# A change to a kernel

A Trainium2 kernel in raw Bass. Each change is traced through the code before it is run; then its result is given, and at the end why.

## The inputs

From the reference program:

~~~python
kernel_name = 'mk_metaformer_d1_conv_nchw512_r4_1ee51f'
~~~

The reference program's inputs, by name, type and shape:

~~~text
x: float32 [16, 128, 16, 16]
L0_conv_w_pw1: float32 [256, 128]
L0_conv_w_pw2: float32 [128, 256]
L0_conv_star_scale: float32 [1]
L0_conv_star_bias: float32 [1]
L0_conv_rw_fc1_w: float32 [64, 128, 1, 1]
L0_conv_rw_fc1_b: float32 [64]
L0_conv_rw_conv_w: float32 [64, 64, 1, 1]
L0_conv_rw_conv_b: float32 [64]
L0_conv_rw_fc2_w: float32 [1024, 64, 1, 1]
L0_conv_rw_fc2_b: float32 [1024]
L0_conv_sp_fc1_w: float32 [64, 128, 3, 3]
L0_conv_sp_fc1_b: float32 [64]
L0_conv_sp_fc2_w: float32 [1024, 64, 3, 3]
L0_conv_sp_fc2_b: float32 [1024]
L0_conv_complex_weights: float32 [16, 9, 4, 2]
L0_conv_spatial_weights: float32 [16, 16, 4]
L0_ffn_gate_w: float32 [8, 128]
L0_ffn_w1: float32 [8, 384, 128]
L0_ffn_w3: float32 [8, 384, 128]
L0_ffn_w2: float32 [8, 128, 384]
~~~

## The kernel

This version passes the check below. Parts that the changes do not touch are left out, as marked.

~~~python
from contextlib import ExitStack
import numpy as np
import concourse.bass as bass
from concourse import mybir
ALU = mybir.AluOpType
ACT = mybir.ActivationFunctionType
AX = mybir.AxisListType
F32 = mybir.dt.float32
F32R = mybir.dt.float32r
I32 = mybir.dt.int32
U32 = mybir.dt.uint32
ds = bass.ds
P = 128
DIM = 128
MED = 2 * DIM
NF = 4
SIZE = 16
FS = SIZE // 2 + 1
PIX = SIZE * SIZE
BATCH = 16
PAIRS = BATCH // 2
HALF = 64
TAPS = 9
PAD = SIZE + 2
NTOK = BATCH * PIX
TILES = NTOK // P
E = 8
HID = 384
HC = HID // P
SLOT_TILES = 2 * TILES + E
BUFS = 8
AHEAD = 5
LN_C_EPS = 1e-6
LN_T_EPS = 1e-5
def fourier_tables():
    h = np.arange(8)[:, None]
    w = np.arange(16)[None, :]
    forward = np.zeros((2, P, P), np.float64)
    inverse = np.zeros((2, P, P), np.float64)
    sel = np.zeros((2, 2, SIZE * FS, 2, P), np.float64)
    def at(ky, kx):
        return (ky % SIZE) * FS + kx
    for par in range(2):
        kys = range(par, SIZE, 2)
        full = [(ky, kx) for ky in kys for kx in range(1, 8)]
        full += [(ky, kx) for ky in kys if 0 < ky < 8 for kx in (0, 8)]
        real = [(ky, kx) for ky in kys if ky in (0, 8) for kx in (0, 8)]
        assert 2 * len(full) + len(real) == P
        for n, (ky, kx) in enumerate(full):
            th = (2 * np.pi / SIZE) * (ky * h + kx * w)
            re, im = n, n + 64
            forward[par, :, re] = np.cos(th).ravel()
            forward[par, :, im] = -np.sin(th).ravel()
            inverse[par, re] = 2 * np.cos(th).ravel() / PIX
            inverse[par, im] = -2 * np.sin(th).ravel() / PIX
            if kx in (0, 8):
                terms = [(at(ky, kx), 0.5, 0.5), (at(-ky, kx), 0.5, -0.5)]
            else:
                terms = [(at(ky, kx), 1.0, 1.0)]
            for b, cr, ci in terms:
                sel[0, 0, b, par, re] += cr
                sel[0, 0, b, par, im] += cr
                sel[1, 1, b, par, re] -= ci
                sel[1, 1, b, par, im] += ci
        for n, (ky, kx) in enumerate(real):
            row = (len(full) + n) if n < 2 else (64 + len(full) + n - 2)
            cs = np.cos((2 * np.pi / SIZE) * (ky * h + kx * w)).ravel()
            forward[par, :, row] = cs
            inverse[par, row] = cs / PIX
            sel[0, 0, at(ky, kx), par, row] = 1.0
    inverse = np.concatenate([inverse, inverse * np.array([1.0, -1.0])[:, None, None]], axis=2)
    sel = sel.transpose(2, 0, 1, 3, 4).reshape(SIZE * FS, 2, 4, P)
    return (forward.transpose(1, 0, 2).astype(np.float32), inverse.transpose(1, 0, 2).astype(np.float32),
            np.ascontiguousarray(sel.astype(np.float32)))
def wait_done(eng, sem, count):
    if isinstance(count, int) and count <= 0:
        return
    eng.wait_ge(sem, count)
def wait_apart(eng, sem, count):
    if not isinstance(count, int):
        count = eng.to_reg(count)
        eng.wait_ge(sem, 1)
    wait_done(eng, sem, count)
def pair_loop(eng, step):
    step(0, 0)
    step(1, 1)
    with eng.Fori(1, PAIRS // 2 - 1) as n:
        for u in range(2):
            step(n * 2 + u, u)
    step(PAIRS - 2, 0)
    step(PAIRS - 1, 1)
def filter_loop(eng, step):
    for i in range(3):
        step(i, i % 2)
    with eng.Fori(1, PAIRS // 2 - 1) as n:
        for k in range(2):
            step(n * 2 + 1 + k, 1 - k)
    step(PAIRS - 1, 1)
# ... lines 99 to 106 left out
def first(i):
    return isinstance(i, int) and i == 0
def last(i, n):
    return isinstance(i, int) and i == n - 1
def deferred(i):
    return isinstance(i, int) and i >= PAIRS - 2
def flat(ap):
    return ap.rearrange("p a n -> p (a n)")
def metaformer(nc, io):
    with ExitStack() as ctx:
        def sb(name, shape, dt=F32):
            return ctx.enter_context(nc.sbuf_tensor(name, shape, dt))
        tn_dram = nc.dram_tensor("tn_dram", (NTOK, DIM), F32).ap()
        y_dram = nc.dram_tensor("y_dram", (2 * NTOK + SLOT_TILES * P, DIM), F32).ap()
        ident = sb("ident", [P, P])
        fwd = sb("fwd", [P, 2, P])
        inv = sb("inv", [P, 2, PIX])
        sp1 = sb("sp1", [P, TAPS, HALF])
        rw1 = sb("rw1", [P, HALF])
        rwc = sb("rwc", [P, P])
        sp1_b = sb("sp1_b", [P, 1])
        rw1_b = sb("rw1_b", [P, 1])
        rwc_b = sb("rwc_b", [P, 1])
        route_b = sb("route_b", [P, 2 * NF * 2])
        wp1 = sb("wp1", [P, MED])
        wp2 = sb("wp2", [P, 2, DIM])
        star_s = sb("star_s", [P, 1])
        star_b = sb("star_b", [P, 1])
        gate = sb("gate", [P, P])
        cw_a = sb("cw_a", [P, NF, 2])
        cw_b = sb("cw_b", [SIZE * FS - P, NF, 2])
        coef = sb("coef", [P, 6, P], F32R)
        coef_hl = sb("coef_hl", [NF, 2, 4 * P + PIX], F32R)
        sw_rows = sb("sw_rows", [NF, PIX])
# ... lines 141 to 144 left out
        T = sb("T", [P, TILES, DIM])
# ... lines 146 to 156 left out
        s_all = sb("s_all", [P, PAIRS, SIZE, SIZE])
# ... lines 158 to 168 left out
        RS = sb("RS", [P, 2, 2, PAIRS, P], F32R)
# ... lines 170 to 172 left out
        spec = sb("spec", [P, 2, PAIRS, 512])
# ... lines 174 to 177 left out
        with nc.sbuf_tensor("star", [P, 2, PAIRS, 512], F32) as star, nc.sbuf_tensor("buf", [P, 8, 512], F32) as buf:
            pass
        w_lo = sb("w_lo", [P, 8192], F32R)
        w3_hi = sb("w3_hi", [P, E * HID], F32R)
        xgt_hl = sb("xgt_hl", [P, 2, 2, P], F32R)
        relu_x, sq_x = buf[:, 0:2, :], buf[:, 2:4, :]
        fold = [[buf[:, 4 + 2 * u + e, :] for e in range(2)] for u in range(2)]
        vt_c = [[buf[:, 2 * u + m, :] for m in range(2)] for u in range(2)]
        tnt = [buf[:, 4, :], buf[:, 5, :]]
        sp2 = shared[:, 0:5 * NF * MED].rearrange("p (t n) -> p t n", t=5)
        sel = s_all[:, 0:4].rearrange("p (a b) c d -> p a (b c d)", a=2)
        sel_b = s_all[0:SIZE * FS - P, 4:8].rearrange("p (a b) c d -> p a (b c d)", a=2)
        def area(tensor, first_col):
            at = [first_col]
            def take(n):
                a = tensor[:, at[0]:at[0] + n]
                at[0] += n
                assert at[0] <= tensor.shape[1]
                return a
            return take
        vb = area(shared[:, :], 0)
# ... lines 199 to 222 left out
        silu, hid, hidt = ([ff(HID), ff(HID)] for _ in range(3))
        w1_hl = (RS[:].rearrange("p c g b m -> p (c g b m)")[:, 0:E * HID], w_lo[:, 0:E * HID])
        w3_hl = (w3_hi[:, :], w_lo[:, E * HID:2 * E * HID])
        cc = area(star_area, 0)
        ya, yb = ([cc(512) for _ in range(4)] for _ in range(2))
        bank = [ctx.enter_context(nc.psum_tensor(f"bank{n}", [P, 512], F32)) for n in range(8)]
        ps_tr, ps_r, ps_pw, ps_x, ps_conv = bank[0], bank[1], bank[2:4], bank[4:6], bank[6:8]
        ps_w, ps_v, ps_y = bank[0:3], (bank[3:5], bank[5:7]), bank[7]
        ps_tot, ps_rank, ps_idx = bank[0], bank[1], bank[2]
        p_x, p_y, p_h1, p_h3, p_ht = bank[0], bank[1], bank[2:4], bank[4:6], bank[6:8]
        S = {n: ctx.enter_context(nc.semaphore(n)) for n in (
            "consts_in tab_in x_in0 x_in1 x_in2 x_in3 route_in w1_in w3_in w2_in w_hi w_lo pad_zero coef_zero mhalf_set coef_ps "
            "coef_hi coef_lo coef_in a_stats a_aggr a_eps a_rstd a_norm a_tr a_xc a_xp a_pw a_conv a_rw1 a_relu_s "
            "a_relu_r a_rw2 a_rsum a_rows a_relu a_sq a_star a_fold a_dft a_spec r_cols r_full r_taps r_mm "
            "r_log r_max r_sub r_exp r_sum r_rec r_norm r_tr r_hi r_lo r_rows b_w b_sw b_p b_cross b_u b_y "
            "b_vt b_vts b_w2 b_t b_stats b_aggr b_eps b_rstd b_norm b_tn0 b_tn1 b_tr b_tnt "
            "b_gate b_logit q_iota q_tri q_dve q_ready q_exp_done q_count q_ranks q_oh_ready q_oh_used q_idx_done "
            "q_tables g_idx s_idx f_tr f_xh f_xt f_h f_silu f_act f_ht f_hts f_y f_ys "
            "c_in0 c_in1 c_in2 c_in3 rs_zero k_zero w_zero r_cat c_sum c_done out_sent").split()}
        S.update({f"{n}{b}": ctx.enter_context(nc.semaphore(f"{n}{b}")) for n in ("g_x", "y_out") for b in range(BUFS)})
        def star_at(j, i):
            return flat(star[:, j, ds(i, 1), :])
        def spec_at(lo, hi, e, i):
            return flat(spec[lo:hi, e, ds(i, 1), :])
        def tokens(i):
            return T[:, ds(i * 4, 4), :]
        def routing_rows(eng, kind):
            eng.wait_ge(S["r_hi"], 1)
            eng.wait_ge(S["r_lo"], 1)
            eng.wait_ge(S["rs_zero"], 1)
            for r in range(4):
                row = 16 * (1 - kind) + 4 * r
                eng.dma_start(RS[row:row + 4].rearrange("f c g b m -> f (c g b) m").bitcast(F32),
                              r_hl[:, r % 2, kind, :].bitcast(F32)).then_inc(S["r_rows"], 16)
        block = ctx.enter_context(nc.Block())
        @block.sync
        def _(sp):
            x_tiles = io["x"].rearrange("(t p) c -> p t c", p=P)
            for c in range(4):
                sp.dma_start(T[:, 8 * c:8 * c + 8, :], x_tiles[:, 8 * c:8 * c + 8, :]).then_inc(S[f"x_in{c}"], 16)
                if c == 0:
                    for dst, name in ((ident, "ident"), (wp1, "wp1"), (sp1, "sp1"), (rw1, "rw1"), (fwd, "fwd")):
                        sp.dma_start(dst[:], io[name]).then_inc(S["consts_in"], 16)
                    for g in range(2):
                        for dst, name in ((sp1_b, "sp1_b"), (rw1_b, "rw1_b"), (rwc_b, "rwc_b")):
                            sp.dma_start(dst[HALF * g:HALF * g + HALF], io[name]).then_inc(S["consts_in"], 16)
                    sp.wait_ge(S["w_zero"], 3)
                    for g in range(2):
                        sp.dma_start(rwc[HALF * g:HALF * g + HALF, HALF * g:HALF * g + HALF], io["rwc"])\
                            .then_inc(S["consts_in"], 16)
                    for dst, name in ((star_s, "star_s"), (star_b, "star_b")):
                        sp.dma_start(dst[:, :], io[name].partition_broadcast(P)).then_inc(S["consts_in"], 16)
            for dst, name in ((inv, "inv"), (wp2, "wp2"), (route_b, "route_b"),
                              (sw_rows, "sw_rows"), (cw_a, "cw_a"), (cw_b, "cw_b")):
                sp.dma_start(dst[:], io[name]).then_inc(S["tab_in"], 16)
            sp.dma_start(gate[:, 0:E], io["gate"]).then_inc(S["tab_in"], 16)
            sp.dma_start(sel, io["sel_a"]).then_inc(S["tab_in"], 16)
            sp.dma_start(sel_b, io["sel_b"]).then_inc(S["tab_in"], 16)
            sp.dma_start(sp2[0:HALF, 0:5], io["sp2_even"]).then_inc(S["route_in"], 16)
            sp.dma_start(sp2[HALF:P, 0:4], io["sp2_odd"]).then_inc(S["route_in"], 16)
            for g in range(2):
                sp.dma_start(rw2[HALF * g:HALF * g + HALF], io["rw2"]).then_inc(S["route_in"], 16)
            sp.wait_ge(S["coef_zero"], 1)
            sp.wait_ge(S["coef_hi"], 2)
            sp.wait_ge(S["coef_lo"], 2)
            for r in range(4):
                sp.dma_start(coef[4 * r:4 * r + 4, 0:4, :].bitcast(F32), coef_hl[:, r // 2, 0:4 * P].rearrange(
                    "f (c k) -> f c k", c=4).bitcast(F32)).then_inc(S["coef_in"], 16)
                sp.dma_start(coef[16 + 4 * r:20 + 4 * r, 4:6, :].bitcast(F32), coef_hl[:, r // 2, 4 * P:4 * P + PIX].rearrange(
                    "f (c k) -> f c k", c=2).bitcast(F32)).then_inc(S["coef_in"], 16)
            routing_rows(sp, 0)
            def store_tn(i, u):
                sp.wait_ge(S["b_norm"], i + 1)
                sp.dma_start(tn_dram[ds(i * (4 * P), 4 * P), :].rearrange("(q p) d -> p q d", p=P),
                             xn[:, u, :, :]).then_inc(S[f"b_tn{u}"], 16)
            pair_loop(sp, store_tn)
            sp.wait_ge(S["b_u"], 2 * PAIRS)
            sp.dma_start(w1s, io["w1"]).then_inc(S["w1_in"], 16)
            sp.dma_start(w3s, io["w3"]).then_inc(S["w3_in"], 16)
            sp.wait_ge(S["b_cross"], 2 * PAIRS)
            sp.dma_start(w2s, io["w2"]).then_inc(S["w2_in"], 16)
            for b in range(BUFS):
                sp.wait_ge(S[f"y_out{b}"], 16 * (SLOT_TILES // BUFS))
            y_tok = y_dram[0:2 * NTOK, :].rearrange("(k t p) d -> k p t d", k=2, p=P)
            for i in range(PAIRS):
                u = i % 4
                wait_done(sp, S["c_done"], i - 3)
                sp.dma_start(ya[u].rearrange("p (t d) -> p t d", t=4), y_tok[0, :, 4 * i:4 * i + 4, :])\
                    .then_inc(S[f"c_in{u}"], 16)
                sp.dma_start(yb[u].rearrange("p (t d) -> p t d", t=4), y_tok[1, :, 4 * i:4 * i + 4, :])\
                    .then_inc(S[f"c_in{u}"], 16)
        @block.gpsimd
        def _(pool):
            pool.memset(rwc[:, :], 0.0).then_inc(S["w_zero"], 1)
            pool.memset(gate[:, :], 0.0).then_inc(S["w_zero"], 1)
            pool.memset(sp2[:, 4], 0.0).then_inc(S["w_zero"], 1)
            pool.memset(mhalf[:, :], -0.5).then_inc(S["mhalf_set"], 1)
            pool.memset(xp[:].rearrange("p u g a b -> p (u g a b)"), 0.0).then_inc(S["pad_zero"], 1)
            pool.memset(coef[:].rearrange("p c k -> p (c k)").bitcast(F32), 0.0).then_inc(S["coef_zero"], 1)
            pool.memset(ones[:, :], 1.0).then_inc(S["q_tri"], 1)
            pool.memset(tri[:, :], 1.0).then_inc(S["q_tri"], 1)
# ... lines 324 to 328 left out
            pool.memset(rw_k[:, :], 0.0).then_inc(S["k_zero"], 1)
            pool.wait_ge(S["mhalf_set"], 1)
            def inv_std(aggr, added, done, eps, i, u):
                wait_apart(pool, S[aggr], i + 1)
                pool.tensor_scalar(var_eps[:, u, :], mv[:, u, :, 1], eps, None, ALU.add).then_inc(S[added], 1)
                wait_apart(pool, S[added], i + 1)
                pool.tensor_tensor(rstd[:, u, :], var_eps[:, u, :], mhalf[:, :], ALU.pow).then_inc(S[done], 1)
            def border(i, u):
                wait_apart(pool, S["a_xc"], i + 1)
                wait_done(pool, S["a_conv"], i - 1)
                pool.tensor_copy(xp[:, u, :, 1:SIZE + 1, 1:SIZE + 1],
                                 xc[:, u, :].rearrange("p (g a b) -> p g a b", g=2, a=SIZE)).then_inc(S["a_xp"], 1)
            def fold_rows(i, u):
                pool.wait_ge(S["a_star"], i * 2 + 2)
                wait_done(pool, S["a_dft"], i * 2 - 2)
                pool.tensor_tensor(fold[u][0], star_at(0, i), star_at(1, i), ALU.add).then_inc(S["a_fold"], 1)
                pool.tensor_tensor(fold[u][1], star_at(0, i), star_at(1, i), ALU.subtract)\
                    .then_inc(S["a_fold"], 1)
            def phase_a(i, u):
                if not last(i, PAIRS):
                    inv_std("a_aggr", "a_eps", "a_rstd", LN_C_EPS, i + 1, 1 - u)
                if not deferred(i):
                    fold_rows(i, u)
                if not last(i, PAIRS):
                    border(i + 1, 1 - u)
            inv_std("a_aggr", "a_eps", "a_rstd", LN_C_EPS, 0, 0)
            pool.wait_ge(S["pad_zero"], 1)
            border(0, 0)
            pair_loop(pool, phase_a)
            fold_rows(PAIRS - 2, 0)
            fold_rows(PAIRS - 1, 1)
            def spatial(i, u):
                for j in range(2):
                    pool.wait_ge(S["b_sw"], i * 2 + j + 1)
                    wait_done(pool, S["b_vt"], i * 2 - 2)
                    pool.tensor_tensor(u_c[u][j], star_at(j, i), sw_c[j], ALU.mult).then_inc(S["b_u"], 1)
            def spectral(i, u):
                for e in range(2):
                    pool.wait_ge(S["b_cross"], i * 2 + e + 1)
                    wait_done(pool, S["b_vt"], i * 2 - 2)
                    pool.tensor_tensor(y_c[u][e], prod[e], cross[e], ALU.add).then_inc(S["b_y"], 1)
# ... lines 370 to 391 left out
            for n, (w, hl) in enumerate(((w1s, w1_hl), (w3s, w3_hl))):
                pool.wait_ge(S["w_hi"], n + 1)
                pool.tensor_tensor(hl[1], w, hl[0].bitcast(F32), ALU.subtract).then_inc(S["w_lo"], 1)
            pool.wait_ge(S["q_tables"], 1)
            for u in range(2):
# ... lines 397 to 405 left out
            def scatter(j, b):
                wait_apart(pool, S["f_ys"], j + 1)
                quad, col = b // 4, b % 4
                if col == 0:
                    pool.tensor_copy(idx_s[quad][:, :], idx_scatter[:, ds(j, 4)]).then_inc(S["s_idx"], 4)
                    wait_apart(pool, S["s_idx"], j + 4)
                pool.indirect_dma_start(y_dram, bass.IndirectOffsetOnAxis(ap=idx_s[quad][:, col:col + 1], axis=0),
                                        yo[b], None).then_inc(S[f"y_out{b}"], 16)
            for b in range(AHEAD):
                gather(b, b)
            def step(j, b):
                if not isinstance(j, int) or j + AHEAD < SLOT_TILES:
                    gather(j + AHEAD, (b + AHEAD) % BUFS)
                if not isinstance(j, int) or j >= 2:
                    scatter(j - 2, (b - 2) % BUFS)
            tile_loop(pool, step)
            scatter(SLOT_TILES - 2, BUFS - 2)
            scatter(SLOT_TILES - 1, BUFS - 1)
        @block.scalar
        def _(act):
            act.wait_ge(S["coef_ps"], 1)
            act.activation(coef_hl[:, 0, 0:4 * P], ps_conv[1][0:NF, :], ACT.Copy).then_inc(S["coef_hi"], 1)
            act.activation(coef_hl[:, 0, 4 * P:4 * P + PIX], sw_rows[:, :], ACT.Copy).then_inc(S["coef_hi"], 1)
            act.wait_ge(S["consts_in"], 16 * 15)
            def image(i, u):
                act.wait_ge(S["a_tr"], i + 1)
                wait_done(act, S["a_rw1"], i - 1)
                wait_done(act, S["a_xp"], i - 1)
                act.activation(xc[:, u, :], ps_tr[:, :], ACT.Copy).then_inc(S["a_xc"], 1)
            def star_relu(i):
                for j in range(2):
                    act.wait_ge(S["a_pw"], i * 2 + j + 1)
                    wait_done(act, S["a_sq"], i * 2 + j - 1)
                    act.activation(relu_x[:, j, :], ps_pw[j][:, :], ACT.Relu).then_inc(S["a_relu"], 1)
            def star_square(i):
                for j in range(2):
                    act.wait_ge(S["a_relu"], i * 2 + j + 1)
                    wait_done(act, S["a_star"], i * 2 + j - 1)
                    act.activation(sq_x[:, j, :], relu_x[:, j, :], ACT.Square).then_inc(S["a_sq"], 1)
            def phase_a(i, u):
                if not deferred(i):
                    star_relu(i)
                    star_square(i)
                act.wait_ge(S["a_conv"], i + 1)
                act.activation(s_all[:, ds(i, 1), :, :].rearrange("p o a b -> p (o a b)"), ps_conv[u][:, 0:PIX],
                               ACT.Relu, bias=sp1_b[:, 0:1]).then_inc(S["a_relu_s"], 1)
                act.wait_ge(S["a_rw1"], i + 1)
                act.activation(r1[:, :], ps_r[:, 0:PIX], ACT.Relu, bias=rw1_b[:, 0:1]).then_inc(S["a_relu_r"], 1)
                if not last(i, PAIRS):
                    image(i + 1, 1 - u)
                act.wait_ge(S["a_rw2"], i + 1)
                act.activation(r2[:, :], ps_r[:, 0:PIX], ACT.Relu, bias=rwc_b[:, 0:1],
                               accum_out=rsum[:, ds(i, 1)]).then_inc(S["a_rsum"], 1)
            image(0, 0)
            pair_loop(act, phase_a)
            star_relu(PAIRS - 2)
            star_square(PAIRS - 2)
            act.wait_ge(S["r_sub"], 1)
            lg_flat = lg[:].rearrange("p s f c b -> p (s f c b)")
            act.activation(lg_flat, lg_flat, ACT.Exp).then_inc(S["r_exp"], 1)
            star_relu(PAIRS - 1)
            act.wait_ge(S["r_tr"], 1)
            act.activation(r_hl[:, 0, :, :].rearrange("p s m -> p (s m)"), ps_tr[:, 0:2 * P], ACT.Copy)\
                .then_inc(S["r_hi"], 1)
            star_square(PAIRS - 1)
            routing_rows(act, 1)
            def spatial(i):
                for j in range(2):
                    act.wait_ge(S["b_w"], i * 6 + j + 1)
                    wait_done(act, S["b_u"], i * 2 + j - 1)
                    act.activation(sw_c[j], ps_w[j][:, :], ACT.Copy).then_inc(S["b_sw"], 1)
            def branch_copy(i, u, m):
                act.wait_ge(S["b_vt"], i * 2 + m + 1)
                wait_done(act, S["b_w2"], i - 1)
                act.activation(vt_c[u][m], ps_v[u][m][:, :], ACT.Copy).then_inc(S["b_vts"], 1)
            def gate_copy(i, u):
                act.wait_ge(S["b_tr"], i + 1)
                wait_done(act, S["b_gate"], i - 1)
                act.activation(tnt[u], ps_v[1 - u][0][:, :], ACT.Copy).then_inc(S["b_tnt"], 1)
            def phase_b(i, u):
                if not last(i, PAIRS):
# ... lines 487 to 497 left out
            for n, (w_in, w, hl) in enumerate((("w1_in", w1s, w1_hl), ("w3_in", w3s, w3_hl))):
# ... lines 499 to 501 left out
                else:
                    act.wait_ge(S["b_gate"], PAIRS)
                act.activation(hl[0], w, ACT.Copy).then_inc(S["w_hi"], 1)
            def x_high(j, u):
                act.wait_ge(S["f_tr"], j + 1)
                wait_done(act, S["f_h"], j - 1)
                act.activation(xgt[u][0], p_x[:, 0:P], ACT.Copy).then_inc(S["f_xh"], 1)
            def hidden_copy(j, u):
                act.wait_ge(S["f_ht"], j + 1)
                wait_done(act, S["f_y"], j - 1)
                act.activation(hidt[u], p_ht[u][:, 0:HID], ACT.Copy).then_inc(S["f_hts"], 1)
            def step(j, u):
                if not last(j, SLOT_TILES):
# ... lines 515 to 521 left out
            tile_loop(act, lambda j, b: step(j, b % 2))
            hidden_copy(SLOT_TILES - 1, 1)
            out_tiles = io["out"].rearrange("(t p) d -> p t d", p=P)
            for i in range(PAIRS):
                act.wait_ge(S["c_done"], i + 1)
                act.dma_start(out_tiles[:, 4 * i:4 * i + 4, :], T[:, 4 * i:4 * i + 4, :]).then_inc(S["out_sent"], 16)
            act.wait_ge(S["out_sent"], 16 * PAIRS)
        @block.tensor
        def _(pe):
            pe.wait_ge(S["tab_in"], 16 * 9)
            n = 0
            for part in range(2):
                for cw, table in ((cw_a, sel), (cw_b, sel_b)):
                    mm = pe.matmul(ps_conv[1][0:NF, :], cw[:, :, part], table[:, part, :], start=(n == 0), stop=(n == 3))
                    n += 1
            mm.then_inc(S["coef_ps"], 1)
            pe.wait_ge(S["consts_in"], 16 * 15)
            pe.wait_ge(S["coef_lo"], 2)
            def transposes(i, u):
                pe.wait_ge(S["a_norm"], i + 1)
                wait_done(pe, S["a_xc"], i)
                for t in range(4):
                    mm = pe.transpose(ps_tr[:, t * P:(t + 1) * P], xn[:, u, t, :], ident[:, :])
                mm.then_inc(S["a_tr"], 1)
            def star_matmul(i, u):
                pe.wait_ge(S["a_xc"], i + 1)
                for j in range(2):
                    wait_done(pe, S["a_relu"], i * 2 + j - 1)
                    for g in range(2):
                        mm = pe.matmul(ps_pw[j][:, g * MED:(g + 1) * MED],
                                       xc[:, u, (2 * g + j) * P:(2 * g + j + 1) * P], wp1[:, :], start=True, stop=True)
                    mm.then_inc(S["a_pw"], 1)
            def forward(i, u):
                for e in range(2):
                    pe.wait_ge(S["a_fold"], i * 2 + e + 1)
                    wait_done(pe, S["a_spec"], i * 2 + e - 1)
                    pe.matmul(ps_x[e][:, :], fwd[:, e, :], fold[u][e], start=True, stop=True).then_inc(S["a_dft"], 1)
            def phase_a(i, u):
                if not deferred(i):
                    star_matmul(i, u)
                wait_done(pe, S["a_relu_s"], i - 1)
                pe.wait_ge(S["a_xp"], i + 1)
                for t in range(TAPS):
                    for g in range(2):
                        mm = pe.matmul(ps_conv[u][HALF * g:HALF * g + HALF, 0:PIX], sp1[:, t, :],
                                       xp[:, u, g, t // 3:t // 3 + SIZE, t % 3:t % 3 + SIZE],
                                       start=(t == 0), stop=(t == TAPS - 1))
                mm.then_inc(S["a_conv"], 1)
                wait_done(pe, S["a_rsum"], i)
                for g in range(2):
                    mm = pe.matmul(ps_r[HALF * g:HALF * g + HALF, 0:PIX], rw1[:, :],
                                   xc[:, u, g * PIX:(g + 1) * PIX], start=True, stop=True)
                mm.then_inc(S["a_rw1"], 1)
                if not last(i, PAIRS):
                    transposes(i + 1, 1 - u)
                pe.wait_ge(S["a_relu_r"], i + 1)
                pe.matmul(ps_r[:, 0:PIX], rwc[:, :], r1[:, :], start=True, stop=True).then_inc(S["a_rw2"], 1)
                if not deferred(i):
                    forward(i, u)
            transposes(0, 0)
            pair_loop(pe, phase_a)
            star_matmul(PAIRS - 2, 0)
            pe.wait_ge(S["route_in"], 64)
            pe.wait_ge(S["w_zero"], 3)
            pe.wait_ge(S["r_cat"], 6)
            pe.wait_ge(S["a_xc"], PAIRS)
            pe.wait_ge(S["a_relu_s"], PAIRS)
            pe.wait_ge(S["a_rsum"], PAIRS)
            for k in range(2 * NF):
                block_k = slice(k % 4 * P, (k % 4 + 1) * P)
                for t in range(5):
                    pe.matmul(ps_conv[k // 4][:, block_k], sp2[:, t, k * P:(k + 1) * P], tap_k[:, t, :],
                              start=(t == 0), stop=(t == 4))
                mm = pe.matmul(bank[k // 4][:, block_k], rw2[:, k * P:(k + 1) * P], rw_k[:, :], start=True, stop=True)
            mm.then_inc(S["r_mm"], 1)
            star_matmul(PAIRS - 1, 1)
            forward(PAIRS - 2, 0)
            pe.wait_ge(S["r_norm"], 1)
            for s in range(2):
                mm = pe.transpose(ps_tr[:, s * P:(s + 1) * P], lg[:, s].rearrange("p f c b -> p (f c b)"),
                                  ident[:, :])
            mm.then_inc(S["r_tr"], 1)
            forward(PAIRS - 1, 1)
            pe.wait_ge(S["coef_in"], 16 * 8)
            pe.wait_ge(S["r_rows"], 16 * 8)
            pe.wait_ge(S["a_spec"], 2 * PAIRS)
            ring = (4, 5, 0, 2, 1, 3)
            def filters(i, order):
                free = ((("b_cross", i * 2 - 1),), (("b_p", i * 2),), (("b_cross", i * 2),),
                        (("b_sw", i * 2 + 1),), (("b_sw", i * 2 + 2),), (("b_p", i * 2 + 1),))
                for n in order:
                    for name, count in free[n]:
                        wait_done(pe, S[name], count)
                    pe.matmul(ps_w[n % 3][:, :], coef[:, ring[n], :],
                              RS[:, :, :, ds(i, 1), :].rearrange("r c g b m -> r g c (b m)"), start=True, stop=True)\
                        .then_inc(S["b_w"], 1)
            def branch(i, u, m):
                pe.wait_ge(S["b_u"], i * 2 + 2)
                if not isinstance(i, int) or i >= 3:
                    if m == 0:
                        pe.wait_ge(S["b_tnt"], i - 2)
                    else:
                        pe.wait_ge(S["b_logit"], i - 2)
                wait_done(pe, S["b_vts"], i * 2 - 3 + m)
                for g in range(2):
                    for j in range(2):
                        pe.matmul(ps_v[u][m][:, (2 * g + j) * P:(2 * g + j + 1) * P],
                                  u_c[u][j][:, g * MED + m * P:g * MED + (m + 1) * P], ident[:, :],
                                  start=(g == 0 and j == 0), stop=False)
                pe.wait_ge(S["b_y"], i * 2 + 2)
                for e in range(2):
                    for g in range(2):
                        mm = pe.matmul(ps_v[u][m][:, g * PIX:(g + 1) * PIX],
                                       y_c[u][e][:, g * MED + m * P:g * MED + (m + 1) * P], inv[:, e, :],
                                       start=False, stop=(e == 1 and g == 1))
                mm.then_inc(S["b_vt"], 1)
            def project(i, u):
                pe.wait_ge(S["b_vts"], i * 2 + 2)
                wait_done(pe, S["b_t"], i)
                for t in range(4):
                    for m in range(2):
                        mm = pe.matmul(ps_y[:, t * P:(t + 1) * P], vt_c[u][m][:, t * P:(t + 1) * P], wp2[:, m, :],
                                       start=(m == 0), stop=(m == 1))
                mm.then_inc(S["b_w2"], 1)
            def turn_tokens(i, u):
                pe.wait_ge(S["b_norm"], i + 1)
                wait_done(pe, S["b_vts"], min(2 * PAIRS, i * 2 + 4) if isinstance(i, int) else i * 2 + 4)
                for t in range(4):
                    mm = pe.transpose(ps_v[1 - u][0][:, t * P:(t + 1) * P], xn[:, u, t, :], ident[:, :])
                mm.then_inc(S["b_tr"], 1)
            def gating(i, u):
                pe.wait_ge(S["b_tnt"], i + 1)
                for t in range(4):
                    mm = pe.matmul(ps_v[1 - u][1][:, t * P:(t + 1) * P], tnt[u][:, t * P:(t + 1) * P], gate[:, :],
                                   start=True, stop=True)
                mm.then_inc(S["b_gate"], 1)
            def phase_b(i, u):
                lagging = not isinstance(i, int) or i >= 2
# ... lines 660 to 663 left out
                if not last(i, PAIRS):
                    filters(i + 1, (3, 4))
                branch(i, u, 0)
                if lagging:
                    turn_tokens(i - 2, u)
                if not last(i, PAIRS):
                    filters(i + 1, (5,))
                branch(i, u, 1)
                if lagging:
                    gating(i - 2, u)
            filters(0, range(6))
            filter_loop(pe, phase_b)
            project(PAIRS - 1, 1)
            for i in range(PAIRS - 2, PAIRS):
                turn_tokens(i, i % 2)
                gating(i, i % 2)
            pe.wait_ge(S["q_tri"], 3)
            pe.wait_ge(S["q_ready"], 2)
            counts = q_cnt.rearrange("p (t e) -> p e t", e=E)
            pe.matmul(ps_tot[:, 0:E * TILES], ones[:, :], counts, start=True, stop=True).then_inc(S["q_count"], 1)
            pe.matmul(ps_rank[:, 0:E * TILES], tri[:, :], counts, start=True, stop=True).then_inc(S["q_count"], 1)
            def place(n, b):
                pe.wait_ge(S["q_oh_ready"], n + 1)
                pe.matmul(ps_idx[:, 0:P], oh_s[b], oh_j[b], start=first(n), stop=last(n, 2 * TILES))\
                    .then_inc(S["q_oh_used"], 1)
# ... lines 689 to 693 left out
            for b in range(4):
                place(2 * TILES - 4 + b, b)
            pe.wait_ge(S["w_hi"], 2)
            pe.wait_ge(S["w_lo"], 2)
            pe.wait_ge(S["w2_in"], 16)
            pe.wait_ge(S["q_tables"], 1)
            def transpose_x(j, b):
                pe.wait_ge(S[f"g_x{b}"], (j - b) * (16 // BUFS) + 16)
                wait_done(pe, S["f_xt"], j)
                pe.transpose(p_x[:, 0:P], xg[b], ident[:, :]).then_inc(S["f_tr"], 1)
            def turn(j, u):
                pe.wait_ge(S["f_act"], j + 1)
                wait_done(pe, S["f_hts"], j - 1)
                for c in range(HC):
                    mm = pe.transpose(p_ht[u][:, c * P:(c + 1) * P], hid[u][:, c * P:(c + 1) * P], ident[:, :])
                mm.then_inc(S["f_ht"], 1)
            def experts_of(n):
                word = pe.value_load(tile_experts[0:1, ds(n, 1)], min_val=0, max_val=E ** BUFS - 1)
                return [(word // E ** k) % E for k in range(BUFS)]
            def down(j, u, e):
                pe.wait_ge(S["f_hts"], j + 1)
                wait_done(pe, S["f_ys"], j)
                for c in range(HC):
                    mm = pe.matmul(p_y[:, 0:DIM], hidt[u][:, c * P:(c + 1) * P], w2s[:, c, ds(e * DIM, DIM)],
                                   start=(c == 0), stop=(c == HC - 1))
                mm.then_inc(S["f_y"], 1)
            def step(j, b):
                u = b % 2
# ... lines 722 to 730 left out
                for n, (xs, ws) in enumerate(((0, 0), (0, 1), (1, 0))):
                    for psum, w_hl in ((p_h1[u], w1_hl), (p_h3[u], w3_hl)):
                        mm = pe.matmul(psum[:, 0:HID], xgt[u][xs], w_hl[ws][:, cols], start=(n == 0), stop=(n == 2))
                mm.then_inc(S["f_h"], 1)
                if not first(j):
                    turn(j - 1, 1 - u)
                if not isinstance(j, int) or j >= 2:
                    down(j - 2, u, held[b - 2] if b >= 2 else before[b])
            held, before = [], []
            transpose_x(0, 0)
            tile_loop(pe, step)
            turn(SLOT_TILES - 1, 1)
            down(SLOT_TILES - 2, 0, held[-2])
            down(SLOT_TILES - 1, 1, held[-1])
        @block.vector
        def _(dve):
            dve.wait_ge(S["coef_hi"], 2)
            dve.tensor_tensor(coef_hl[:, 1, 0:4 * P], ps_conv[1][0:NF, :], coef_hl[:, 0, 0:4 * P].bitcast(F32),
                              ALU.subtract).then_inc(S["coef_lo"], 1)
            dve.tensor_tensor(coef_hl[:, 1, 4 * P:4 * P + PIX], sw_rows[:, :],
                              coef_hl[:, 0, 4 * P:4 * P + PIX].bitcast(F32), ALU.subtract).then_inc(S["coef_lo"], 1)
            def stats(ph, i, u):
                for t in range(4):
                    op = dve.bn_stats(st6[:, u, t, :], flat(T[:, ds(i * 4 + t, 1), :]))
                op.then_inc(S[ph + "_stats"], 1)
                wait_apart(dve, S[ph + "_stats"], i + 1)
                for t in range(4):
                    op = dve.bn_aggr(mv[:, u, t, :], st6[:, u, t, :])
                op.then_inc(S[ph + "_aggr"], 1)
            def normalise(ph, i, u):
                dve.wait_ge(S[ph + "_rstd"], i + 1)
                for t in range(4):
                    op = dve.tensor_scalar(xn[:, u, t, :], flat(T[:, ds(i * 4 + t, 1), :]), mv[:, u, t, 0:1],
                                           rstd[:, u, t:t + 1], ALU.subtract, ALU.mult)
                op.then_inc(S[ph + "_norm"], 1)
            def star_scale(i):
                for j in range(2):
                    dve.wait_ge(S["a_sq"], i * 2 + j + 1)
                    dve.tensor_scalar(star_at(j, i), sq_x[:, j, :], star_s[:, 0:1], star_b[:, 0:1], ALU.mult, ALU.add)\
                        .then_inc(S["a_star"], 1)
            def spectrum_copy(i):
                for e in range(2):
                    dve.wait_ge(S["a_dft"], i * 2 + e + 1)
                    dve.tensor_copy(spec_at(0, P, e, i), ps_x[e][:, :]).then_inc(S["a_spec"], 1)
            def phase_a(i, u):
                if isinstance(i, int) and i == 1:
                    for c in range(1, 4):
                        dve.wait_ge(S[f"x_in{c}"], 16)
                if not last(i, PAIRS):
                    stats("a", i + 1, 1 - u)
                if not deferred(i):
                    star_scale(i)
                if not last(i, PAIRS):
                    wait_done(dve, S["a_tr"], i)
                    normalise("a", i + 1, 1 - u)
                dve.wait_ge(S["a_relu_s"], i + 1)
                dve.tensor_reduce(rows[:, 1, ds(i, 1), :].rearrange("p o a -> p (o a)"),
                                  s_all[:, ds(i, 1), :, :].rearrange("p o a b -> p (o a) b"), AX.X, ALU.add)\
                    .then_inc(S["a_rows"], 1)
                if not deferred(i):
                    spectrum_copy(i)
            dve.wait_ge(S["x_in0"], 16)
            dve.wait_ge(S["consts_in"], 16 * 15)
            stats("a", 0, 0)
            normalise("a", 0, 0)
            pair_loop(dve, phase_a)
            dve.wait_ge(S["a_rows"], PAIRS)
            dve.tensor_tensor(rows[:, 0], rows[:, 1], s_all[:, :, :, SIZE - 1], ALU.subtract).then_inc(S["r_cols"], 1)
            dve.tensor_tensor(rows[:, 2], rows[:, 1], s_all[:, :, :, 0], ALU.subtract).then_inc(S["r_cols"], 1)
            dve.wait_ge(S["r_cols"], 2)
            dve.tensor_reduce(tap_sum[:, 1], rows[:], AX.X, ALU.add).then_inc(S["r_full"], 1)
            dve.wait_ge(S["r_full"], 1)
            dve.tensor_tensor(tap_sum[:, 0], tap_sum[:, 1], rows[:, :, :, SIZE - 1], ALU.subtract)\
                .then_inc(S["r_taps"], 1)
            dve.tensor_tensor(tap_sum[:, 2], tap_sum[:, 1], rows[:, :, :, 0], ALU.subtract).then_inc(S["r_taps"], 1)
            dve.wait_ge(S["r_taps"], 2)
            dve.wait_ge(S["a_rsum"], PAIRS)
            dve.wait_ge(S["k_zero"], 2)
            taps = tap_sum[:].rearrange("p y x b -> p (y x) b")
            for g in range(2):
                half, cols = slice(HALF * g, HALF * g + HALF), slice(PAIRS * g, PAIRS * g + PAIRS)
                dve.tensor_copy(tap_k[0:HALF, 0:5, cols], taps[half, 0:TAPS:2, :]).then_inc(S["r_cat"], 1)
                dve.tensor_copy(tap_k[HALF:P, 0:4, cols], taps[half, 1:TAPS:2, :]).then_inc(S["r_cat"], 1)
                dve.tensor_copy(rw_k[half, cols], rsum[half, :]).then_inc(S["r_cat"], 1)
            star_scale(PAIRS - 2)
            dve.wait_ge(S["tab_in"], 16 * 9)
            dve.wait_ge(S["r_mm"], 1)
            for s, banks in ((0, ps_conv), (1, bank[0:2])):
                for h in range(2):
                    dve.scalar_tensor_tensor(
                        out=lg[:, s].rearrange("p f c b -> p (f c) b")[:, 4 * h:4 * h + 4],
                        in0=banks[h][:, :].rearrange("p (k n) -> p k n", k=4)[:, :, 0:BATCH], scalar=1.0 / PIX,
                        in1=route_b[:, 8 * s + 4 * h:8 * s + 4 * h + 4].unsqueeze(2).to_broadcast([P, 4, BATCH]),
                        op0=ALU.mult, op1=ALU.add).then_inc(S["r_log"], 1)
            lg_f = lg[:].rearrange("p s f c b -> p s f (c b)")
# ... lines 826 to 862 left out
            def normalise_tokens(i, u):
                wait_done(dve, S[f"b_tn{u}"], i * 8 - 8 * u)
                wait_done(dve, S["b_tr"], i - 1)
                normalise("b", i, u)
            def logit_copy(i, u):
                dve.wait_ge(S["b_gate"], i + 1)
                dve.tensor_copy(logits[:, ds(i * 4, 4), :],
                                ps_v[1 - u][1][:, :].rearrange("p (t e) -> p t e", t=4)[:, :, 0:E])\
                    .then_inc(S["b_logit"], 1)
# ... lines 872 to 890 left out
            def then(op):
                done[0] += 1
                op.then_inc(S["q_dve"], 1)
                dve.wait_ge(S["q_dve"], done[0])
            def by_tile(a):
                return a.rearrange("p (t e) -> p t e", e=E)
            def over_experts(a):
                return a.unsqueeze(2).to_broadcast([P, TILES, E])
# ... lines 899 to 901 left out
            for k in range(2):
# ... lines 903 to 907 left out
                if k == 0:
                    then(dve.scalar_tensor_tensor(out=by_tile(q_l2), in0=by_tile(q_oh[0]), scalar=-3.0e38, in1=source,
                                                  op0=ALU.mult, op1=ALU.add))
                    source = by_tile(q_l2)
            dve.tensor_tensor(q_diff, q_m[1], q_m[0], ALU.subtract).then_inc(S["q_ready"], 1)
            dve.tensor_tensor(q_cnt, q_oh[0], q_oh[1], ALU.add).then_inc(S["q_ready"], 1)
            dve.wait_ge(S["q_exp_done"], 1)
# ... lines 915 to 944 left out
            def one_hot(n, b):
                wait_done(dve, S["q_oh_used"], n - 3)
                dve.tensor_scalar(oh_s[b], q_row, q_low[:, ds(n, 1)], None, ALU.is_equal)
                dve.tensor_scalar(oh_j[b], q_row, q_high[:, ds(n, 1)], q_id1[:, ds(n, 1)], ALU.is_equal, ALU.mult)\
                    .then_inc(S["q_oh_ready"], 1)
# ... lines 950 to 972 left out
            def x_low(j, u):
                dve.wait_ge(S["f_xh"], j + 1)
                wait_done(dve, S["f_h"], j - 1)
                dve.tensor_tensor(xgt[u][1], p_x[:, 0:P], xgt[u][0].bitcast(F32), ALU.subtract).then_inc(S["f_xt"], 1)
            def y_copy(j, b):
                dve.wait_ge(S["f_y"], j + 1)
                wait_done(dve, S[f"y_out{b}"], (j - b) * (16 // BUFS))
                dve.tensor_copy(yo[b], p_y[:, 0:DIM]).then_inc(S["f_ys"], 1)
# ... lines 981 to 1011 left out
    forward, inverse, sel = fourier_tables()
    cw = L0_conv_complex_weights.reshape(SIZE * FS, NF, 2)
# ... lines 1014 to 1038 left out
def kernel(**inputs):
# ... lines 1040 to 1043 left out
    io = {k: nc.dram_tensor(f"in_{k}", a.shape, mybir.dt.from_np(a.dtype), kind="ExternalInput").ap()
          for k, a in arrays.items()}
    io["out"] = nc.dram_tensor("out", (NTOK, DIM), F32, kind="ExternalOutput").ap()
# ... lines 1047 to 1051 left out
~~~

## The check

Each version is built for the chip and then run in the instruction-level simulator with its race detector on. The run must end, and the outputs must be finite and agree with the reference within bounds. A version can fail by a data race, a semaphore race, a deadlock, NaN or inf, wrong values, a read of memory that it has not written, or a refusal by the build. The simulator fills memory that was never written with NaN and refuses most reads of bytes that still belong to an earlier tile.

## Change 1, to the kernel above

~~~diff
--- before.py
+++ after.py
@@ -30,6 +30,7 @@
 SLOT_TILES = 2 * TILES + E
 BUFS = 8
 AHEAD = 5
+X_CHUNKS = (0, 4, 12, 20, TILES)
 LN_C_EPS = 1e-6
 LN_T_EPS = 1e-5
 def fourier_tables():
@@ -185,8 +186,7 @@
         vt_c = [[buf[:, 2 * u + m, :] for m in range(2)] for u in range(2)]
         tnt = [buf[:, 4, :], buf[:, 5, :]]
         sp2 = shared[:, 0:5 * NF * MED].rearrange("p (t n) -> p t n", t=5)
-        sel = s_all[:, 0:4].rearrange("p (a b) c d -> p a (b c d)", a=2)
-        sel_b = s_all[0:SIZE * FS - P, 4:8].rearrange("p (a b) c d -> p a (b c d)", a=2)
+        sel, sel_b = spec[:, 0, PAIRS - 2:PAIRS, :], spec[0:SIZE * FS - P, 1, PAIRS - 2:PAIRS, :]
         def area(tensor, first_col):
             at = [first_col]
             def take(n):
@@ -231,7 +231,7 @@
         ps_tot, ps_rank, ps_idx = bank[0], bank[1], bank[2]
         p_x, p_y, p_h1, p_h3, p_ht = bank[0], bank[1], bank[2:4], bank[4:6], bank[6:8]
         S = {n: ctx.enter_context(nc.semaphore(n)) for n in (
-            "consts_in tab_in x_in0 x_in1 x_in2 x_in3 route_in w1_in w3_in w2_in w_hi w_lo pad_zero coef_zero mhalf_set coef_ps "
+            "ident_in consts_in tab_in x_in0 x_in1 x_in2 x_in3 route_in w1_in w3_in w2_in w_hi w_lo pad_zero coef_zero mhalf_set coef_ps "
             "coef_hi coef_lo coef_in a_stats a_aggr a_eps a_rstd a_norm a_tr a_xc a_xp a_pw a_conv a_rw1 a_relu_s "
             "a_relu_r a_rw2 a_rsum a_rows a_relu a_sq a_star a_fold a_dft a_spec r_cols r_full r_taps r_mm "
             "r_log r_max r_sub r_exp r_sum r_rec r_norm r_tr r_hi r_lo r_rows b_w b_sw b_p b_cross b_u b_y "
@@ -254,27 +254,21 @@
                 row = 16 * (1 - kind) + 4 * r
                 eng.dma_start(RS[row:row + 4].rearrange("f c g b m -> f (c g b) m").bitcast(F32),
                               r_hl[:, r % 2, kind, :].bitcast(F32)).then_inc(S["r_rows"], 16)
+        CONSTS = 16 * 14
         block = ctx.enter_context(nc.Block())
         @block.sync
         def _(sp):
             x_tiles = io["x"].rearrange("(t p) c -> p t c", p=P)
+            consts = ((), ((wp1, "wp1"), (sp1, "sp1")), ((fwd, "fwd"),), ())
             for c in range(4):
-                sp.dma_start(T[:, 8 * c:8 * c + 8, :], x_tiles[:, 8 * c:8 * c + 8, :]).then_inc(S[f"x_in{c}"], 16)
-                if c == 0:
-                    for dst, name in ((ident, "ident"), (wp1, "wp1"), (sp1, "sp1"), (rw1, "rw1"), (fwd, "fwd")):
-                        sp.dma_start(dst[:], io[name]).then_inc(S["consts_in"], 16)
-                    for g in range(2):
-                        for dst, name in ((sp1_b, "sp1_b"), (rw1_b, "rw1_b"), (rwc_b, "rwc_b")):
-                            sp.dma_start(dst[HALF * g:HALF * g + HALF], io[name]).then_inc(S["consts_in"], 16)
-                    sp.wait_ge(S["w_zero"], 3)
-                    for g in range(2):
-                        sp.dma_start(rwc[HALF * g:HALF * g + HALF, HALF * g:HALF * g + HALF], io["rwc"])\
-                            .then_inc(S["consts_in"], 16)
-                    for dst, name in ((star_s, "star_s"), (star_b, "star_b")):
-                        sp.dma_start(dst[:, :], io[name].partition_broadcast(P)).then_inc(S["consts_in"], 16)
+                for dst, name in consts[c]:
+                    sp.dma_start(dst[:], io[name]).then_inc(S["consts_in"], 16)
+                t = X_CHUNKS[c]
+                sp.dma_start(T[:, t:X_CHUNKS[c + 1], :], x_tiles[:, t:X_CHUNKS[c + 1], :]).then_inc(S[f"x_in{c}"], 16)
             for dst, name in ((inv, "inv"), (wp2, "wp2"), (route_b, "route_b"),
                               (sw_rows, "sw_rows"), (cw_a, "cw_a"), (cw_b, "cw_b")):
                 sp.dma_start(dst[:], io[name]).then_inc(S["tab_in"], 16)
+            sp.wait_ge(S["w_zero"], 3)
             sp.dma_start(gate[:, 0:E], io["gate"]).then_inc(S["tab_in"], 16)
             sp.dma_start(sel, io["sel_a"]).then_inc(S["tab_in"], 16)
             sp.dma_start(sel_b, io["sel_b"]).then_inc(S["tab_in"], 16)
@@ -423,10 +417,17 @@
             scatter(SLOT_TILES - 1, BUFS - 1)
         @block.scalar
         def _(act):
-            act.wait_ge(S["coef_ps"], 1)
-            act.activation(coef_hl[:, 0, 0:4 * P], ps_conv[1][0:NF, :], ACT.Copy).then_inc(S["coef_hi"], 1)
-            act.activation(coef_hl[:, 0, 4 * P:4 * P + PIX], sw_rows[:, :], ACT.Copy).then_inc(S["coef_hi"], 1)
-            act.wait_ge(S["consts_in"], 16 * 15)
+            act.dma_start(ident[:, :], io["ident"]).then_inc(S["ident_in"], 16)
+            act.dma_start(rw1[:, :], io["rw1"]).then_inc(S["consts_in"], 16)
+            for dst, name in ((star_s, "star_s"), (star_b, "star_b")):
+                act.dma_start(dst[:, :], io[name].partition_broadcast(P)).then_inc(S["consts_in"], 16)
+            for g in range(2):
+                for dst, name in ((sp1_b, "sp1_b"), (rw1_b, "rw1_b"), (rwc_b, "rwc_b")):
+                    act.dma_start(dst[HALF * g:HALF * g + HALF], io[name]).then_inc(S["consts_in"], 16)
+            act.wait_ge(S["w_zero"], 3)
+            for g in range(2):
+                act.dma_start(rwc[HALF * g:HALF * g + HALF, HALF * g:HALF * g + HALF], io["rwc"])\
+                    .then_inc(S["consts_in"], 16)
             def image(i, u):
                 act.wait_ge(S["a_tr"], i + 1)
                 wait_done(act, S["a_rw1"], i - 1)
@@ -457,9 +458,13 @@
                 act.activation(r2[:, :], ps_r[:, 0:PIX], ACT.Relu, bias=rwc_b[:, 0:1],
                                accum_out=rsum[:, ds(i, 1)]).then_inc(S["a_rsum"], 1)
             image(0, 0)
+            act.wait_ge(S["consts_in"], CONSTS)
             pair_loop(act, phase_a)
             star_relu(PAIRS - 2)
             star_square(PAIRS - 2)
+            act.wait_ge(S["coef_ps"], 1)
+            act.activation(coef_hl[:, 0, 0:4 * P], ps_x[0][0:NF, :], ACT.Copy).then_inc(S["coef_hi"], 1)
+            act.activation(coef_hl[:, 0, 4 * P:4 * P + PIX], sw_rows[:, :], ACT.Copy).then_inc(S["coef_hi"], 1)
             act.wait_ge(S["r_sub"], 1)
             lg_flat = lg[:].rearrange("p s f c b -> p (s f c b)")
             act.activation(lg_flat, lg_flat, ACT.Exp).then_inc(S["r_exp"], 1)
@@ -467,8 +472,8 @@
             act.wait_ge(S["r_tr"], 1)
             act.activation(r_hl[:, 0, :, :].rearrange("p s m -> p (s m)"), ps_tr[:, 0:2 * P], ACT.Copy)\
                 .then_inc(S["r_hi"], 1)
+            routing_rows(act, 1)
             star_square(PAIRS - 1)
-            routing_rows(act, 1)
             def spatial(i):
                 for j in range(2):
                     act.wait_ge(S["b_w"], i * 6 + j + 1)
@@ -528,15 +533,7 @@
             act.wait_ge(S["out_sent"], 16 * PAIRS)
         @block.tensor
         def _(pe):
-            pe.wait_ge(S["tab_in"], 16 * 9)
-            n = 0
-            for part in range(2):
-                for cw, table in ((cw_a, sel), (cw_b, sel_b)):
-                    mm = pe.matmul(ps_conv[1][0:NF, :], cw[:, :, part], table[:, part, :], start=(n == 0), stop=(n == 3))
-                    n += 1
-            mm.then_inc(S["coef_ps"], 1)
-            pe.wait_ge(S["consts_in"], 16 * 15)
-            pe.wait_ge(S["coef_lo"], 2)
+            pe.wait_ge(S["ident_in"], 16)
             def transposes(i, u):
                 pe.wait_ge(S["a_norm"], i + 1)
                 wait_done(pe, S["a_xc"], i)
@@ -579,8 +576,17 @@
                 if not deferred(i):
                     forward(i, u)
             transposes(0, 0)
+            pe.wait_ge(S["consts_in"], CONSTS)
             pair_loop(pe, phase_a)
             star_matmul(PAIRS - 2, 0)
+            pe.wait_ge(S["tab_in"], 16 * 9)
+            pe.wait_ge(S["a_spec"], 2 * (PAIRS - 2))
+            n = 0
+            for part in range(2):
+                for cw, table in ((cw_a, sel), (cw_b, sel_b)):
+                    mm = pe.matmul(ps_x[0][0:NF, :], cw[:, :, part], table[:, part, :], start=(n == 0), stop=(n == 3))
+                    n += 1
+            mm.then_inc(S["coef_ps"], 1)
             pe.wait_ge(S["route_in"], 64)
             pe.wait_ge(S["w_zero"], 3)
             pe.wait_ge(S["r_cat"], 6)
@@ -595,16 +601,16 @@
                 mm = pe.matmul(bank[k // 4][:, block_k], rw2[:, k * P:(k + 1) * P], rw_k[:, :], start=True, stop=True)
             mm.then_inc(S["r_mm"], 1)
             star_matmul(PAIRS - 1, 1)
+            pe.wait_ge(S["coef_lo"], 2)
             forward(PAIRS - 2, 0)
             pe.wait_ge(S["r_norm"], 1)
             for s in range(2):
                 mm = pe.transpose(ps_tr[:, s * P:(s + 1) * P], lg[:, s].rearrange("p f c b -> p (f c b)"),
                                   ident[:, :])
             mm.then_inc(S["r_tr"], 1)
-            forward(PAIRS - 1, 1)
             pe.wait_ge(S["coef_in"], 16 * 8)
             pe.wait_ge(S["r_rows"], 16 * 8)
-            pe.wait_ge(S["a_spec"], 2 * PAIRS)
+            pe.wait_ge(S["a_relu"], 2 * PAIRS)
             ring = (4, 5, 0, 2, 1, 3)
             def filters(i, order):
                 free = ((("b_cross", i * 2 - 1),), (("b_p", i * 2),), (("b_cross", i * 2),),
@@ -671,7 +677,10 @@
                 branch(i, u, 1)
                 if lagging:
                     gating(i - 2, u)
-            filters(0, range(6))
+            filters(0, (0, 1, 2, 3))
+            forward(PAIRS - 1, 1)
+            filters(0, (4, 5))
+            pe.wait_ge(S["a_spec"], 2 * PAIRS)
             filter_loop(pe, phase_b)
             project(PAIRS - 1, 1)
             for i in range(PAIRS - 2, PAIRS):
@@ -744,11 +753,6 @@
             down(SLOT_TILES - 1, 1, held[-1])
         @block.vector
         def _(dve):
-            dve.wait_ge(S["coef_hi"], 2)
-            dve.tensor_tensor(coef_hl[:, 1, 0:4 * P], ps_conv[1][0:NF, :], coef_hl[:, 0, 0:4 * P].bitcast(F32),
-                              ALU.subtract).then_inc(S["coef_lo"], 1)
-            dve.tensor_tensor(coef_hl[:, 1, 4 * P:4 * P + PIX], sw_rows[:, :],
-                              coef_hl[:, 0, 4 * P:4 * P + PIX].bitcast(F32), ALU.subtract).then_inc(S["coef_lo"], 1)
             def stats(ph, i, u):
                 for t in range(4):
                     op = dve.bn_stats(st6[:, u, t, :], flat(T[:, ds(i * 4 + t, 1), :]))
@@ -773,8 +777,8 @@
                     dve.wait_ge(S["a_dft"], i * 2 + e + 1)
                     dve.tensor_copy(spec_at(0, P, e, i), ps_x[e][:, :]).then_inc(S["a_spec"], 1)
             def phase_a(i, u):
-                if isinstance(i, int) and i == 1:
-                    for c in range(1, 4):
+                if isinstance(i, int) and i < 2:
+                    for c in ((1,), (2, 3))[i]:
                         dve.wait_ge(S[f"x_in{c}"], 16)
                 if not last(i, PAIRS):
                     stats("a", i + 1, 1 - u)
@@ -790,9 +794,9 @@
                 if not deferred(i):
                     spectrum_copy(i)
             dve.wait_ge(S["x_in0"], 16)
-            dve.wait_ge(S["consts_in"], 16 * 15)
             stats("a", 0, 0)
             normalise("a", 0, 0)
+            dve.wait_ge(S["consts_in"], CONSTS)
             pair_loop(dve, phase_a)
             dve.wait_ge(S["a_rows"], PAIRS)
             dve.tensor_tensor(rows[:, 0], rows[:, 1], s_all[:, :, :, SIZE - 1], ALU.subtract).then_inc(S["r_cols"], 1)
@@ -813,6 +817,11 @@
                 dve.tensor_copy(tap_k[HALF:P, 0:4, cols], taps[half, 1:TAPS:2, :]).then_inc(S["r_cat"], 1)
                 dve.tensor_copy(rw_k[half, cols], rsum[half, :]).then_inc(S["r_cat"], 1)
             star_scale(PAIRS - 2)
+            dve.wait_ge(S["coef_hi"], 2)
+            dve.tensor_tensor(coef_hl[:, 1, 0:4 * P], ps_x[0][0:NF, :], coef_hl[:, 0, 0:4 * P].bitcast(F32),
+                              ALU.subtract).then_inc(S["coef_lo"], 1)
+            dve.tensor_tensor(coef_hl[:, 1, 4 * P:4 * P + PIX], sw_rows[:, :],
+                              coef_hl[:, 0, 4 * P:4 * P + PIX].bitcast(F32), ALU.subtract).then_inc(S["coef_lo"], 1)
             dve.wait_ge(S["tab_in"], 16 * 9)
             dve.wait_ge(S["r_mm"], 1)
             for s, banks in ((0, ps_conv), (1, bank[0:2])):
~~~

### Trace

1. The diff, hunk by hunk.
- `X_CHUNKS` is added, and `sel`/`sel_b` move from `s_all` to pairs 6 and 7 of `spec`.
- Semaphore `ident_in` is new, and `CONSTS = 16 * 14`.
- The sync queue loads x in chunks 0-4, 4-12, 12-20 and 20-32. It keeps `wp1`, `sp1`, `fwd`, and its `w_zero` wait moves down to just before the gate load.
- The scalar queue loads the other constants. Its coefficient copies move after `star_square(PAIRS - 2)` and read `ps_x[0]` (bank 4). `routing_rows(act, 1)` now precedes `star_square(PAIRS - 1)`.
- On the tensor engine the coefficient matmuls move after `star_matmul(PAIRS - 2, 0)` and into bank 4. `coef_lo` is waited before `forward(PAIRS - 2, 0)`. `forward(PAIRS - 1, 1)` moves between `filters(0, (0, 1, 2, 3))` and `filters(0, (4, 5))`. The `a_spec` wait moves after those, and an `a_relu` wait takes its old place.
- On the vector engine the coefficient subtractions move after `star_scale(PAIRS - 2)`, and the x chunk waits are split over i=0 and i=1.

2. Constant counts. Sync: `wp1`, `sp1`, `fwd` = 3. Scalar: `rw1` 1, star 2, biases 6, `rwc` 2 = 11. The total is 14, so 224, which equals `CONSTS`. Two queues increment one semaphore, but every wait asks for the full total, so no partial fill can satisfy it. `tab_in` has 6+3 = 9 loads, matching `16 * 9`.

3. First reads of constants. `transposes(0, 0)` reads only `xn` and `ident`, covered by `pe.wait_ge(S["ident_in"], 16)`. `image(0, 0)` is a Copy with no bias operand. `stats`/`normalise` for pair 0 use `T`, `mv`, `rstd`. Each of PE, ACT and DVE waits for `CONSTS` before `pair_loop`. Pool reads none of these constants in its printed code.

4. Does each x tile arrive before its read? Pair 0 reads tiles 0-3, chunk 0, behind `x_in0`. At i=0 `((1,), (2, 3))[0]` waits for chunk 1 before stats of tiles 4-7. At i=1 it waits for chunks 2 and 3, before tiles 8-11. Middle trip i=4 reads tiles 20-23, already present. The chunks end at TILES=32, so all are loaded.

5. The memset/DMA overlaps. Pool zeroes `rwc`, `gate` and `sp2[:, 4]`, each adding one to `w_zero`. The scalar queue waits for 3 before `rwc`. Sync waits for 3 before `gate`, and the `sp2` loads come later on the same queue. All three overlaps remain ordered.

6. `sel` shape: `spec[:, 0, 6:8, :]` is [128, 2, 512], as the old view was. `sel_b` is [16, 2, 512], at partition 0. `table[:, part, :]` is 512 contiguous columns, and the output is one bank, 4 partitions. Legal.

7. Who else writes those `spec` bytes? `spectrum_copy(i)` in the pair loop runs only for i up to 5. The copies for 6 and 7 wait for `a_dft` of 13 and up, incremented by `forward` of pairs 6 and 7, after the coefficient matmuls in PE program order. Matmuls complete in program order, so the table reads are finished. No printed code reads pair 6 or 7 earlier.

8. Bank 4. Before the coefficient matmuls PE waits `a_spec` >= 12, so pair 5's copies are done. Scalar reads after `coef_ps`. Vector waits `coef_hi` >= 2 and then reads, so the two readers do not overlap. `forward(PAIRS - 2, 0)` follows the `coef_lo` >= 2 wait. The start flag is on n=0 only and nothing else opens in bank 4 during that group. Closed.

9. Is there a cycle at the new place? PE needs `a_spec` 12, given by vector inside its pair loop. Scalar needs `a_pw` 14 for `star_relu(6)`, issued before the coefficient block, and vector's `a_star` 12 for the square. Vector gives `r_cat` and runs `star_scale(6)` on `a_sq` 14 before its `coef_hi` wait. Scalar then meets `coef_ps`. PE next waits `r_cat` 6 and `a_rsum` 8, both earlier in their streams. `r_mm` follows, and the softmax begins. No cycle.

10. `sw_rows` is read by scalar after `coef_ps`, whose matmuls followed PE's `tab_in` wait. Later uses of `inv`, `wp2` and `gate` on PE also follow that moved wait.

11. The sync queue reaches `coef_lo` later than before. What it has ahead of `coef` are loads with no dependency on that, and `routing_rows(sp, 0)` needs `r_hi`, which does not depend on `coef_in`. No cycle.

12. Scalar's `routing_rows(act, 1)` waits for `r_lo` before `star_square(7)`. Does vector raise `r_lo` before `star_scale(7)`, which needs `a_sq` 15? Those vector lines are left out. PE also now holds `forward(PAIRS - 1, 1)` behind `r_rows`, so `r_lo` must likewise precede `spectrum_copy(7)`. `r_hi` is raised by scalar before `star_square(7)`, so an order of `r_lo` then `star_scale(7)` fits, but it cannot be confirmed. No printed line shows a cycle.

13. Early filters. n=0,1,2,3 write banks 0,1,2,0. Bank 0 was `ps_tr`, read by the routing hi copy and presumably the lo subtraction; all `r_rows` DMAs wait for `r_hi` and `r_lo`, and PE waits for 128. Bank 1 was read by the logit operations, before `r_norm`. Bank 2 is `ps_pw[0]`, read by `star_relu(7)`, closed by `pe.wait_ge(S["a_relu"], 2 * PAIRS)`; the removed `a_spec` wait had covered this indirectly. Filter 3 reuses bank 0 after `b_sw` 1.

14. Can filter 3 stall ahead of `forward(7)`? `b_sw` 1 comes from scalar's `spatial(0)`, which needs `b_w` 1 and no vector product. Scalar reaches it after `star_square(7)`, which needs `a_relu` and `a_star` 14 at most. `forward(7)` then needs `a_fold` 15 and 16 from pool after `a_star` 16, and `a_spec` 13 and 14. Filter 5 needs `b_p` 1, from vector, after it has `spectrum_copy(7)` served. Since `forward(7)` precedes filters 4 and 5, that order works.

15. `forward(7)` writes banks 4 and 5. Filters use banks 0 to 2 only. `branch` uses banks 3 to 6, but runs in `filter_loop`, behind the moved `a_spec` >= 16. Bank 3 (`ps_pw[1]`) is covered by `a_relu` 16.

16. SBUF during the overlap: `fold[1]` is `buf` 6 and 7. `vt_c` (`buf` 0 to 3) is written only after `b_vt`, beyond the `a_spec` wait. `sw_c` is written after `b_w` 1, when `sp2` has been read by PE. No clash appears.

17. Weighing. Counts, chunk coverage, bank 4 reuse and the `spec` overlay all close. The riskiest new access is filter 2 writing bank 2 before pair 7 is transformed, closed by the `a_relu` 16 wait. What stays open is a deadlock if the unseen vector order puts `r_lo` after `star_scale(7)`. The printed lines give no such order, so the forecast is a pass.

Verdict before the run: it passes the check (chance of passing: 85 in 100).

### Result

The version passed the check.

## Why change 1 passed

A near version failed with a data race:

~~~text
RaceCondition: Single-core race (core 0)
WRITE(gate) without proper synchronization with prior op WRITE(gate) which is Pool instruction #6, but this WRITE is only synchronized with Pool instructions through #4. The current op is SDMA packets on HWDGE queue of SP (qSPDynamicHW) engines 0,1,2,3,4,5,6,7,8,9,10,11,12,13,14,15 (#13 on engine 0).
Prior Instruction I-163 :  PL Memset out=[dt.float32@gate_set:[[128, 128], [1, 128]]] mode=Const constant=0  update:S[w_zero]++1
[cut]
~~~

From that version to this one:

~~~diff
--- before.py
+++ after.py
@@ -269,4 +269,5 @@
                               (sw_rows, "sw_rows"), (cw_a, "cw_a"), (cw_b, "cw_b")):
                 sp.dma_start(dst[:], io[name]).then_inc(S["tab_in"], 16)
+            sp.wait_ge(S["w_zero"], 3)
             sp.dma_start(gate[:, 0:E], io["gate"]).then_inc(S["tab_in"], 16)
             sp.dma_start(sel, io["sel_a"]).then_inc(S["tab_in"], 16)
@@ -608,8 +609,7 @@
                                   ident[:, :])
             mm.then_inc(S["r_tr"], 1)
-            forward(PAIRS - 1, 1)
             pe.wait_ge(S["coef_in"], 16 * 8)
             pe.wait_ge(S["r_rows"], 16 * 8)
-            pe.wait_ge(S["a_spec"], 2 * PAIRS)
+            pe.wait_ge(S["a_relu"], 2 * PAIRS)
             ring = (4, 5, 0, 2, 1, 3)
             def filters(i, order):
@@ -678,5 +678,8 @@
                 if lagging:
                     gating(i - 2, u)
-            filters(0, range(6))
+            filters(0, (0, 1, 2, 3))
+            forward(PAIRS - 1, 1)
+            filters(0, (4, 5))
+            pe.wait_ge(S["a_spec"], 2 * PAIRS)
             filter_loop(pe, phase_b)
             project(PAIRS - 1, 1)
~~~

The place that breaks most easily is the gate load on the sync queue. Pool zeroes all of `gate` with `pool.memset(gate[:, :], 0.0)`, then the DMA writes `gate[:, 0:E]`. The old kernel ordered them by `sp.wait_ge(S["w_zero"], 3)` before the `rwc` loads. Change 1 moves those loads to the scalar queue, whose own wait orders nothing on sync. This version keeps a sync wait directly before the gate load. It also covers the later load of `sp2[0:HALF, 0:5]`, which overlaps `pool.memset(sp2[:, 4], 0.0)`.

The near version lacks exactly that sync line. Its message names WRITE(gate) on the SP queue against the Pool memset that updates `w_zero`, with synchronisation only "through #4" where #6 was needed. The rule comes from the message and the code: two writers of the same bytes on different engines need a wait from which the first one's completion follows.

The near version's other differences concern the tensor engine. Here `forward(PAIRS - 1, 1)` runs after four filters. `pe.wait_ge(S["a_relu"], 2 * PAIRS)` covers the reads of bank 2 by `star_relu(PAIRS - 1)`, and `pe.wait_ge(S["a_spec"], 2 * PAIRS)` stands before `filter_loop`, whose branches use banks 4 and 5. Removing either wait is not run.

On a chip. No chip run of this version is shown, and a pass in the simulator leaves that open.

The trace in hindsight. The forecast was right. Step 5 decided it: it names the three memsets and the sync wait that orders `gate` and `sp2`. Step 13 closes bank 2.

Step 14 is false in "needs `a_relu` and `a_star` 14 at most": `star_square(PAIRS - 1)` waits for `a_relu` 15 and 16, and for `a_star` 13 and 14. The conclusion stands, since `star_relu(PAIRS - 1)` runs earlier on the same engine.

Step 12, the place of `r_lo`, rested on left-out vector lines; the pass settles in the simulator that no deadlock arises. Step 13's "presumably the lo subtraction", step 14's order of `b_p` after `spectrum_copy`, and step 16's placement of `sw_c` were also guesses about left-out lines.

To carry over. When DMA loads move to another queue, list every later load on the old queue that relied on the wait moved with them, above all loads into buffers that another engine zeroes first.
